# Edge-weight scaling in the first two edge-network layers: broadcast fp32 rows read from DRAM in place of a ones-matmul into PSUM

A Trainium2 kernel in raw Bass, reviewed for correctness before it was run.

## The reference

~~~python
import numpy as np
import jax
import jax.numpy as jnp
def _softmax(x, axis=-1):
    return jax.nn.softmax(x, axis=axis)
def _gelu(x):
    return jax.nn.gelu(x, approximate=True)
def _silu(x):
    return jax.nn.silu(x)
def _sigmoid(x):
    return jax.nn.sigmoid(x)
def _layernorm(x, axis=-1, eps=1e-05):
    m = jnp.mean(x, axis=axis, keepdims=True)
    v = jnp.var(x, axis=axis, keepdims=True)
    return (x - m) / jnp.sqrt(v + eps)
def _scatter_add(tgt, idx, src, axis=0):
    return tgt.at[idx].add(src)
def _segment_sum(src, seg, n):
    return jax.ops.segment_sum(src, seg, n)
kernel_name = 'mk_gnn_preln_d2_gnn_r64_2a3422'
def setup_inputs(seed: int=0):
    np.random.seed(seed)
    _w = jnp.asarray
    def _rec_inputs():
        import jax
        import jax.numpy as jnp
        _gk = jax.random.key(seed)
        x = -0.0003713 + 1 * jax.random.normal(jax.random.fold_in(_gk, 1), (100000, 128), jnp.float32)
        src = jax.random.randint(jax.random.fold_in(_gk, 2), (50000,), 0, 100000, jnp.int32)
        dst = jax.random.randint(jax.random.fold_in(_gk, 3), (50000,), 0, 100000, jnp.int32)
        _o = jnp.argsort(dst, stable=True)
        src = src[_o]
        dst = dst[_o]
        edge_weight = jax.random.uniform(jax.random.fold_in(_gk, 12), (50000,), jnp.float32, 0.0, 0.999998)
        return (x, src, dst, edge_weight)
    x, src, dst, edge_weight = _rec_inputs()
    def _L0_gnn_setup():
        import jax, jax.numpy as jnp
        import numpy as np
        NEG_SLOPE = 0.2
        EPS = 1e-16
        N_NODES = 100000
        N_EDGES = 25000
        CHANNELS = 128
        M_LAYERS = 3
        def _gat_conv(x, src, dst, W, a_src, a_dst, b, n_nodes):
            h = x @ W
            s = h @ a_src
            d = h @ a_dst
            e = s[src] + d[dst]
            e = jnp.where(e > 0, e, NEG_SLOPE * e)
            e_max = jax.ops.segment_max(e, dst, num_segments=n_nodes)
            e_max = jnp.where(jnp.isfinite(e_max), e_max, 0.0)
            w = jnp.exp(e - e_max[dst])
            denom = jax.ops.segment_sum(w, dst, num_segments=n_nodes)
            alpha = w / (denom[dst] + EPS)
            out = jax.ops.segment_sum(alpha[:, None] * h[src], dst, num_segments=n_nodes)
            return out + b
        key = jax.random.key(seed)
        k1, k2, k3, k4, k5 = jax.random.split(key, 5)
        x = jax.random.normal(k1, (N_NODES, CHANNELS), dtype=jnp.float32)
        edge_index = jax.random.randint(k2, (2, N_EDGES), 0, N_NODES, dtype=jnp.int64)
        Ws = jax.random.normal(k3, (M_LAYERS, CHANNELS, CHANNELS), dtype=jnp.float32) / np.sqrt(CHANNELS)
        att_src = jax.random.normal(k4, (M_LAYERS, CHANNELS), dtype=jnp.float32) / np.sqrt(CHANNELS)
        att_dst = jax.random.normal(k5, (M_LAYERS, CHANNELS), dtype=jnp.float32) / np.sqrt(CHANNELS)
        bias = jnp.zeros((M_LAYERS, CHANNELS), dtype=jnp.float32)
        return {'x': x, 'edge_index': edge_index, 'Ws': Ws, 'att_src': att_src, 'att_dst': att_dst, 'bias': bias}
    _L0_gnn_all = _L0_gnn_setup()
    _L0_gnn_in = {k: v for k, v in _L0_gnn_all.items() if k in ('Ws', 'att_src', 'att_dst', 'bias')}
    del _L0_gnn_all
    def _L1_gnn_setup():
        import jax, jax.numpy as jnp
        import numpy as np
        N = 50000
        E = 12500
        D = 128
        def _glorot(key, shape):
            fan_in = shape[0]
            return jax.random.normal(key, shape, dtype=jnp.float32) * (1.0 / np.sqrt(fan_in))
        def _gnn_layer(edge_index, x, edge_attr, norm, We, be, Wn, bn):
            src, dst = (edge_index[0], edge_index[1])
            parts = [x[src], x[dst]]
            if edge_attr is not None:
                parts.append(edge_attr)
            e = jax.nn.relu(jnp.concatenate(parts, axis=-1) @ We + be)
            msg = e * norm[:, None] if norm is not None else e
            agg = jax.ops.segment_sum(msg, dst, num_segments=x.shape[0])
            x_new = jax.nn.relu(jnp.concatenate([x, agg], axis=-1) @ Wn + bn)
            return (x_new, e)
        key = jax.random.key(seed)
        ks = jax.random.split(key, 16)
        inp = {'edge_index': jax.random.randint(ks[0], (2, E), 0, N, dtype=jnp.int64), 'z': jax.random.normal(ks[1], (N, D), dtype=jnp.float32), 'norm': jax.random.uniform(ks[2], (E,), dtype=jnp.float32), 'We0': _glorot(ks[3], (2 * D, D)), 'be0': jnp.zeros((D,), jnp.float32), 'Wn0': _glorot(ks[4], (2 * D, D)), 'bn0': jnp.zeros((D,), jnp.float32), 'We1': _glorot(ks[5], (3 * D, D)), 'be1': jnp.zeros((D,), jnp.float32), 'Wn1': _glorot(ks[6], (2 * D, D)), 'bn1': jnp.zeros((D,), jnp.float32), 'We2': _glorot(ks[7], (3 * D, D)), 'be2': jnp.zeros((D,), jnp.float32), 'Wn2': _glorot(ks[8], (2 * D, D)), 'bn2': jnp.zeros((D,), jnp.float32)}
        return inp
    _L1_gnn_all = _L1_gnn_setup()
    _L1_gnn_in = {k: v for k, v in _L1_gnn_all.items() if k in ('We0', 'be0', 'Wn0', 'bn0', 'We1', 'be1', 'Wn1', 'bn1', 'We2', 'be2', 'Wn2', 'bn2')}
    del _L1_gnn_all
    return {'x': x, 'src': src, 'dst': dst, 'edge_weight': edge_weight, 'L0_gnn_Ws': _L0_gnn_in['Ws'], 'L0_gnn_att_src': _L0_gnn_in['att_src'], 'L0_gnn_att_dst': _L0_gnn_in['att_dst'], 'L0_gnn_bias': _L0_gnn_in['bias'], 'L1_gnn_We0': _L1_gnn_in['We0'], 'L1_gnn_be0': _L1_gnn_in['be0'], 'L1_gnn_Wn0': _L1_gnn_in['Wn0'], 'L1_gnn_bn0': _L1_gnn_in['bn0'], 'L1_gnn_We1': _L1_gnn_in['We1'], 'L1_gnn_be1': _L1_gnn_in['be1'], 'L1_gnn_Wn1': _L1_gnn_in['Wn1'], 'L1_gnn_bn1': _L1_gnn_in['bn1'], 'L1_gnn_We2': _L1_gnn_in['We2'], 'L1_gnn_be2': _L1_gnn_in['be2'], 'L1_gnn_Wn2': _L1_gnn_in['Wn2'], 'L1_gnn_bn2': _L1_gnn_in['bn2']}
def reference(x, src, dst, edge_weight, L0_gnn_Ws, L0_gnn_att_src, L0_gnn_att_dst, L0_gnn_bias, L1_gnn_We0, L1_gnn_be0, L1_gnn_Wn0, L1_gnn_bn0, L1_gnn_We1, L1_gnn_be1, L1_gnn_Wn1, L1_gnn_bn1, L1_gnn_We2, L1_gnn_be2, L1_gnn_Wn2, L1_gnn_bn2):
    import jax
    import jax.numpy as jnp
    def _L0_gnn_ref(x, edge_index, Ws, att_src, att_dst, bias):
        import jax, jax.numpy as jnp
        import numpy as np
        NEG_SLOPE = 0.2
        EPS = 1e-16
        N_NODES = 100000
        N_EDGES = 25000
        CHANNELS = 128
        M_LAYERS = 3
        def _gat_conv(x, src, dst, W, a_src, a_dst, b, n_nodes):
            h = x @ W
            s = h @ a_src
            d = h @ a_dst
            e = s[src] + d[dst]
            e = jnp.where(e > 0, e, NEG_SLOPE * e)
            e_max = jax.ops.segment_max(e, dst, num_segments=n_nodes)
            e_max = jnp.where(jnp.isfinite(e_max), e_max, 0.0)
            w = jnp.exp(e - e_max[dst])
            denom = jax.ops.segment_sum(w, dst, num_segments=n_nodes)
            alpha = w / (denom[dst] + EPS)
            out = jax.ops.segment_sum(alpha[:, None] * h[src], dst, num_segments=n_nodes)
            return out + b
        n = x.shape[0]
        loop = jnp.arange(n, dtype=edge_index.dtype)
        src = jnp.concatenate([edge_index[0], loop])
        dst = jnp.concatenate([edge_index[1], loop])
        for m in range(Ws.shape[0]):
            x = x + jax.nn.sigmoid(_gat_conv(x, src, dst, Ws[m], att_src[m], att_dst[m], bias[m], n))
        return x
    def _L1_gnn_ref(edge_index, z, norm, We0, be0, Wn0, bn0, We1, be1, Wn1, bn1, We2, be2, Wn2, bn2):
        import jax, jax.numpy as jnp
        import numpy as np
        N = 50000
        E = 12500
        D = 128
        def _glorot(key, shape):
            fan_in = shape[0]
            return jax.random.normal(key, shape, dtype=jnp.float32) * (1.0 / np.sqrt(fan_in))
        def _gnn_layer(edge_index, x, edge_attr, norm, We, be, Wn, bn):
            src, dst = (edge_index[0], edge_index[1])
            parts = [x[src], x[dst]]
            if edge_attr is not None:
                parts.append(edge_attr)
            e = jax.nn.relu(jnp.concatenate(parts, axis=-1) @ We + be)
            msg = e * norm[:, None] if norm is not None else e
            agg = jax.ops.segment_sum(msg, dst, num_segments=x.shape[0])
            x_new = jax.nn.relu(jnp.concatenate([x, agg], axis=-1) @ Wn + bn)
            return (x_new, e)
        x, edge_attr = _gnn_layer(edge_index, z, None, norm, We0, be0, Wn0, bn0)
        x, edge_attr = _gnn_layer(edge_index, x, edge_attr, norm, We1, be1, Wn1, bn1)
        x, edge_attr = _gnn_layer(edge_index, x, edge_attr, norm, We2, be2, Wn2, bn2)
        return x
    edge_index = jnp.stack([src, dst])
    h = jnp.maximum(_layernorm(x, axis=-1), 0.0)
    x = x + _L0_gnn_ref(h, edge_index, L0_gnn_Ws, L0_gnn_att_src, L0_gnn_att_dst, L0_gnn_bias)
    h = jnp.maximum(_layernorm(x, axis=-1), 0.0)
    x = x + _L1_gnn_ref(edge_index, h, edge_weight, L1_gnn_We0, L1_gnn_be0, L1_gnn_Wn0, L1_gnn_bn0, L1_gnn_We1, L1_gnn_be1, L1_gnn_Wn1, L1_gnn_bn1, L1_gnn_We2, L1_gnn_be2, L1_gnn_Wn2, L1_gnn_bn2)
    return x
_drawn_inputs = setup_inputs
def setup_inputs(seed=0):
    import zlib
    import numpy as np
    out = dict(_drawn_inputs(seed))
    spreads = {'L0_gnn_bias': (0.0, 0.549),
     'L1_gnn_be0': (0.0, 0.8),
     'L1_gnn_bn0': (0.0, 0.8),
     'L1_gnn_be1': (0.0, 0.8),
     'L1_gnn_bn1': (0.0, 2.0),
     'L1_gnn_be2': (0.0, 2.0),
     'L1_gnn_bn2': (0.0, 2.0)}
    factors = {'edge_weight': 4.354,
     'L0_gnn_att_src': 6.411,
     'L0_gnn_att_dst': 55.159,
     'L1_gnn_We0': 3.938,
     'L1_gnn_We1': 3.498,
     'L1_gnn_We2': 3.83}
    for name, (base, spread) in spreads.items():
        noise = np.random.default_rng([zlib.crc32(name.encode()), seed]).standard_normal(out[name].shape)
        drawn = base * np.exp(spread * noise) if base else spread * noise
        out[name] = jnp.asarray(drawn.astype(out[name].dtype))
    for name, factor in factors.items():
        out[name] = (out[name] * factor).astype(out[name].dtype)
    return out
~~~

## The kernel before

This version passed the check below.

Parts that the change does not touch are left out, as marked.

~~~python
import numpy as np
import concourse.bass as bass
from concourse import mybir
from contextlib import ExitStack
N = 100000
E = 50000
C = 128
P = 128
U = 4
GE = -(-E // (P * U))
EP = GE * P * U
NB = GE * U * 2
BJ = 7
BP = NB // BJ
ROWS = EP + NB + N
NODE0 = EP + NB
GN = N // (P * U)
MG = 4
MU = MG * U
NM = -(-N // (P * MU))
GT = NM * MG
LP = (N - (NM - 1) * P * MU) // MU
TAIL = N - GN * P * U
TP, TU = 80, 2
MAPP, MAPN = 125, 800
UN = 20
MR = UN // MG
SG = 7
FIRST = 32
ER, ED = 16, 13
assert MAPP * MAPN == N and TP * TU == TAIL and BP * BJ == NB and BP <= P and (NM - 1) * P * MU + LP * MU == N and LP <= P and GE % SG == 0
LAYERS = 3
SKIP = 1 << 18
FAR = 1.0e30
EPS = 1e-5
SLOPE = 0.2
NEWTON = 3
LN_LAG, NSC = 16, 3
NF = 8
MW = NF
DSTI, OUTL, OUTF, LASTS, FIRSTS, LASTM = range(6)
MAPPED = (LASTS, FIRSTS)
UE = 6
UX = 4
class Turn:
# ... lines 46 to 50 left out
    def count(self, more=1):
        return self.value(self.c + more, self.un)
    def uses(self, more=1, each=16, since=0, before=0):
        first = since + (self.slot - since) % self.un
        return self.value(((self.c - first) // self.un + before + more) * each, each)
# ... lines 56 to 59 left out
    def at(self, size):
        return self.value((self.c - self.base) * size, self.un * size)
def pipeline(eng, groups, work, un, base=0):
    low = min(lag for lag, _ in work)
    work = [(lag - low, fn) for lag, fn in work]
# ... lines 65 to 88 left out
def after_dma(eng, sem, g, each=16, since=0):
    if g.i is not None or g.c - since >= g.un:
        eng.wait_ge(sem, g.uses(0, each, since))
def after_dma_of(eng, sems, g, back, each=16, since=0):
    if g.i is not None or g.c - since >= back:
        old = g.before(back)
        eng.wait_ge(sems[old.slot], old.uses(1, each, since))
def after_both(eng, other, g, shift, same):
    n = g.c + shift
# ... lines 98 to 108 left out
def build(nc, x, edges, edge_w, dst_rows, src_lookups, bnd_rows, bnd_cols, bnd_numbers, slot_numbers, node_numbers,
# ... lines 110 to 112 left out
    ALU, ACT = mybir.AluOpType, mybir.ActivationFunctionType
    V, S, T, Q = nc.vector, nc.scalar, nc.tensor, nc.gpsimd
    ds = bass.ds
    NT = GE * U
    def dram(name, shape, dt=f32):
        return nc.dram_tensor(name, shape, dt, kind="Internal").ap()
    tables = [dram("table0", [N, C])] + [dram(f"table{l}", [ROWS, C]) for l in range(1, 2 * LAYERS)]
    own0 = dram("own0", [EP, C])
    raw_rows = dram("raw_rows", [EP, C])
    mid_rows = dram("mid_rows", [EP, C])
    records = dram("records", [GE, P, U * NF])
    node_map = dram("node_map", [N, MW], i32)
    lookups = dram("lookups", [GE, P, U, MW], i32)
    keep_rows = dram("keep_rows", [1, EP + U * P], u8)
    keep_floats = dram("keep_floats", [1, EP + U * P])
    far_rows = dram("far_rows", [NT, P])
    tile_fars = dram("tile_fars", [1, NT])
    dots = dram("dots", [2, EP])
    own_scalars = [dram(f"own_scalars{k}", [NT, P]) for k in range(2)]
    decays = dram("decays", [NT, P])
    not_owner = dram("not_owner", [1, EP + U * P], bf16)
    norm_rows = dram("norm_rows", [GE, 3, U * P], bf16)
    edge_feats = dram("edge_feats", [GE, C, U * P])
    with ExitStack() as ctx:
        def sb(name, shape, dt=f32, c=None):
            return (c or ctx).enter_context(nc.sbuf_tensor(name, shape, dt))
        settled = {}
        in_phase = []
        def sem(name):
            in_phase.append(nc.alloc_semaphore(name=name))
            return in_phase[-1]
        def end_phase(done=None):
            done = list(in_phase if done is None else done)
            nc.clear_and_free_semaphores(done)
            in_phase[:] = [s for s in in_phase if not any(s is d for d in done)]
            nc.all_engine_barrier()
        def settle(eng):
            if eng.engine not in settled:
                settled[eng.engine] = nc.alloc_semaphore(name=f"settled_{len(settled)}")
# ... lines 152 to 154 left out
        banks = [ctx.enter_context(nc.psum_tensor(f"bank{k}", [P, U, P], f32)) for k in range(8)]
# ... lines 156 to 176 left out
        with ExitStack() as c1:
# ... lines 178 to 189 left out
            tmp = sb("tmp", [P, 3, NT], f32, c1)
            rec = sb("rec", [P, NT, NF], f32, c1)
            row_i = sb("row_i", [GE, U * P], i32, c1)
            row_f = sb("row_f", [GE, U * P], f32, c1)
            before = sb("before", [GE, 1], f32, c1)
            before_i = sb("before_i", [GE, 1], i32, c1)
            keep8 = sb("keep8", [GE + 1, U * P], u8, c1)
            keep_f = sb("keep_f", [GE + 1, U * P], f32, c1)
            negs = sb("negs", [GE + 1, U * P], bf16, c1)
            slot_row = sb("slot_row", [GE, U * P], f32, c1)
            norm_row = sb("norm_row", [GE, U * P], f32, c1)
            norm_part = sb("norm_part", [GE, 3, U * P], bf16, c1)
            first_slot = sb("first_slot", [GE, U * P], f32, c1)
            in_row = sb("in_row", [GE, U * P], f32, c1)
            all_kept = sb("all_kept", [GE, U * P], f32, c1)
            far_row = sb("far_row", [GE, U * P], f32, c1)
            tile_kept = sb("tile_kept", [GE, U, P], f32, c1)
            tile_far = sb("tile_far", [GE, U], f32, c1)
            carries = sb("carries", [1, 2, GE], f32, c1)
            open_first = sb("open_first", [1, GE + 1], f32, c1)
            opened = sb("opened", [GE, 1], f32, c1)
            nothing = sb("nothing", [BP, BJ, C], f32, c1)
            f_dst, f_nxt, f_clip = edge_f[:, 0, :], edge_f[:, 2, :], edge_f[:, 3, :]
            rec_i = rec[:, :, :].bitcast(i32)
            kf = keep_f[0:GE, :]
# ... lines 215 to 217 left out
            for l, (a, b) in enumerate(((We0, Wn0), (We1, Wn1), (We2, Wn2))):
                consts += [(we[l][:, :, :], a.rearrange("(k p) c -> p k c", p=C)),
                           (wn[l][:, :, :], b.rearrange("(k p) c -> p k c", p=C))]
            edge_loads = [(edge_i[:, :, :], edges), (wcol[:, :], edge_w), (slots[:, :], slot_numbers),
                          (row_i[:, :], dst_rows.rearrange("g u e -> g (u e)")),
                          (before_i[1:GE, :], dst_rows[0:GE - 1, U - 1, P - 1:P])]
            mark = {}
            with nc.Block() as block:
                @block.vector
                def _(v):
# ... lines 228 to 259 left out
                    seen()
                    do(V.tensor_tensor(kf[:, 1:U * P], row_f[:, 1:U * P], row_f[:, 0:U * P - 1], ALU.is_equal))
                    do(V.tensor_tensor(kf[:, 0:1], row_f[:, 0:1], before[:, :], ALU.is_equal))
                    v.wait_ge(s_tr, 2)
                    do(V.tensor_copy(slot_row[:, :], flat_banks[2][0:GE, :]))
                    do(V.tensor_copy(norm_row[:, :], flat_banks[3][0:GE, :]))
                    seen()
                    do(V.tensor_copy(keep8[0:GE, :], kf))
                    do(V.tensor_scalar(negs[0:GE, :], kf, -FAR, None, ALU.mult))
                    do(V.tensor_scalar(in_row[:, :], kf, -1.0, 1.0, ALU.mult, ALU.add))
                    do(V.tensor_tensor_scan(all_kept[:, :], kf, kf, 1.0, ALU.mult, ALU.mult))
                    do(V.tensor_copy(norm_part[:, 0, :], norm_row[:, :]))
                    seen()
                    do(V.tensor_scalar(far_row[:, :], in_row[:, :], -FAR, None, ALU.mult))
                    do(V.tensor_tensor(in_row[:, :], in_row[:, :], slot_row[:, :], ALU.mult))
                    for k in (1, 2):
                        do(V.tensor_tensor(norm_row[:, :], norm_row[:, :], norm_part[:, k - 1, :], ALU.subtract))
                        seen()
                        do(V.tensor_copy(norm_part[:, k, :], norm_row[:, :]))
                        seen()
                    do(V.tensor_tensor_scan(first_slot[:, :], kf, in_row[:, :], 0.0, ALU.mult, ALU.add))
                    mark["rows"] = n[0]
                    for u in range(U):
                        of = keep_f[0:GE, u * P:(u + 1) * P]
                        do(V.tensor_tensor_scan(tile_kept[:, u, :], of, of, 1.0, ALU.mult, ALU.mult))
# ... lines 285 to 379 left out
                def _(sp):
# ... lines 381 to 385 left out
                        sp.dma_start(*edge_loads[-1]).then_inc(s_el, 16)
                    for to, of in consts:
                        sp.dma_start(to, of).then_inc(s_cl, 16)
                    sp.wait_ge(s_dv, mark["map"])
                    sp.dma_start(node_map.rearrange("(p n) w -> p n w", p=MAPP), map_rows[:, :, :]).then_inc(s_st, 16)
                    sp.wait_ge(s_dv, mark["unused"])
                    for l in range(1, 2 * LAYERS):
                        sp.dma_start(tables[l][EP:NODE0, :].rearrange("(j p) c -> p j c", p=BP), nothing[:, :, :])\
                          .then_inc(s_st, 16)
                    sp.wait_ge(s_dv, mark["rows"])
                    sp.dma_start(norm_rows.rearrange("g k e -> g (k e)"),
                                 norm_part[:, :, :].rearrange("g k e -> g (k e)")).then_inc(s_st, 16)
                    sp.dma_start(keep_rows.rearrange("a (g e) -> (a g) e", e=U * P), keep8[:, :]).then_inc(s_st, 16)
                    sp.dma_start(keep_floats.rearrange("a (g e) -> (a g) e", e=U * P), keep_f[:, :]).then_inc(s_st, 16)
                    sp.dma_start(not_owner.rearrange("a (g e) -> (a g) e", e=U * P), negs[:, :]).then_inc(s_st, 16)
                    sp.dma_start(far_rows.rearrange("(g u) e -> g (u e)", u=U), far_row[:, :]).then_inc(s_st, 16)
                    sp.wait_ge(s_dv, mark["fars"])
                    sp.dma_start(tile_fars.rearrange("a (g u) -> (a g) u", u=U), tile_far[:, :]).then_inc(s_st, 16)
                    sp.wait_ge(s_dv, mark["records"])
                    sp.dma_start(records.rearrange("g p w -> p g w"),
                                 rec[:, :, :].rearrange("p (g u) f -> p g (u f)", u=U)).then_inc(s_st, 16)
                    sp.wait_ge(s_st, 16 * (2 * LAYERS + 7))
        end_phase()
        def norm_sems(name):
            return {k: sem(f"{name}_{k}") for k in ("stats", "moments", "var", "root", "rstd", "shift", "done")}
# ... lines 411 to 449 left out
        with ExitStack() as c2:
            def ring(name, n):
                return Ring([sb(f"{name}{k}", [P, U, C], f32, c2) for k in range(n)])
            def macro_tiles(name, shape):
# ... lines 454 to 483 left out
            LAG_P, LAG_B = [7, 9, 11], [9, 11, 13]
            LAG_ZP, LAG_ZB = [23, 24, 25], [24, 25, 26]
            with nc.Block() as block:
# ... lines 487 to 512 left out
                def _(q):
# ... lines 514 to 521 left out
                    def gather_x(g):
                        b = g.slot
                        q.wait_ge(p_es[b], g.uses())
                        settle(q)
                        after_dma(q, p_rs[b], g)
# ... lines 527 to 538 left out
                    def store_x(g):
                        b = g.slot
                        q.wait_ge(p_gx[b], g.uses(1, 16 * U))
                        settle(q)
                        q.dma_start(slot_rows(raw_rows, g), edge_rows[b][:, :, :]).then_inc(p_rs[b], 16)
# ... lines 544 to 546 left out
                    def load_src(g):
                        after_dma(q, p_lk[g.slot], g, 16 * U)
                        settle(q)
                        q.dma_start(gi[g.slot][:, :], src_lookups[ds(g.at(1), 1), :, :].rearrange(
                            "a p u -> (a p) u")).then_inc(p_gi[g.slot], 16)
                    def look_up(g):
                        b = g.slot
                        q.wait_ge(p_gi[b], g.uses())
                        settle(q)
                        after_dma(q, p_ls[b], g)
# ... lines 557 to 561 left out
                    def store_lookups(g):
                        b = g.slot
                        q.wait_ge(p_lk[b], g.uses(1, 16 * U))
                        settle(q)
                        q.dma_start(lookups[ds(g.at(1), 1), :, :, :].rearrange("a p u w -> (a p) u w"),
# ... lines 567 to 572 left out
                def _(pe):
                    def enter(bank, of, ready, copied, made):
                        def fn(g):
                            p = parts(g)
# ... lines 577 to 623 left out
                def _(a):
                    def apply(k_, done, rows, to, landed, entered):
# ... lines 626 to 637 left out
                        return fn
                    def enter(bank, to, made, copied, used, back):
                        def fn(g):
                            p = parts(g)
# ... lines 642 to 670 left out
                def _(v):
# ... lines 672 to 677 left out
                    def stats(k_, rows, loaded):
                        def fn(g):
                            t = st[(g.c // MG + k_ * LN_LAG // MG) % 2]
                            if loaded and opens(g):
                                v.wait_ge(loaded[(g.c // MG) % MR], macro(g).uses())
                            if not loaded:
                                v.wait_ge(d_rw[2], g.count())
# ... lines 685 to 692 left out
                    def scales(g):
                        if not closes(g):
                            return
                        S_ = g.c // MG
# ... lines 697 to 793 left out
        def edges_pass(first_rows, first_gathered):
# ... lines 795 to 799 left out
            with ExitStack() as c2:
# ... lines 801 to 805 left out
                with nc.Block() as block:
                    @block.sync
                    def _(sp):
                        def load(g):
                            ready(sp, done, g - ER + 1)
                            sp.dma_start(rows[g % ER][:, :, :], group_rows(raw_rows, g)).then_inc(ld[g % ER], 16)
                        def store(g):
                            sp.wait_ge(done, g + 1)
# ... lines 814 to 826 left out
                    def _(v):
# ... lines 828 to 835 left out
                        def stats(g):
                            landed(v, ld, g)
                            for u in range(U):
                                norm(V.bn_stats(st[g // SG % 2][:, g % SG * U + u, :], rows[g % ER][:, u, :]))
                        def scales(g):
                            if g not in ends:
                                return
# ... lines 843 to 874 left out
                        def copy_dots(g):
                            v.wait_ge(dotted, g + 1)
                            left(v, ds_, g)
                            V.tensor_copy(dt[g % 2][:, :], flat_banks[2 + g % 2][0:2, :]).then_inc(out_ready, 1)
                        flat(GE, [(4, newton), (5, newton), (6, newton), (6, shifts), (ED + 3, copy_dots), (3, stats), (3, scales)])
                    @block.scalar
                    def _(a):
# ... lines 882 to 891 left out
                        def copy(g):
                            a.wait_ge(turned, g + 1)
                            ready(a, dotted, g - 1)
                            S.activation(hT[g % 2][:, :], flat_banks[g % 2], ACT.Copy).then_inc(copied, 1)
                        flat(GE, [(ED, apply), (ED + 1, copy)])
                    @block.tensor
# ... lines 898 to 920 left out
        def gat_pass(l, rows_before, gathered_before):
            last_layer = l == LAYERS - 1
            ends = [(S_ + 1) * SG - 1 for S_ in range(GE // SG)]
            XR, OR = FIRST if l == 0 else 20, 9
            G0 = len(rows_before)
            XN = SG + 5 if last_layer else 4
# ... lines 927 to 941 left out
            with ExitStack() as c2:
# ... lines 943 to 956 left out
                ST = SG * U
# ... lines 958 to 974 left out
                with nc.Block() as block:
                    @block.vector
                    def _(v):
# ... lines 978 to 1150 left out
                        def stats(g):
                            s, i = g // SG, g % SG * U
                            v.wait_ge(new, g + 1)
                            for u in range(U):
                                norm(V.bn_stats(st[s % 2][:, i + u, :], xn[g % XN][:, u, :]))
                        def scales(g):
                            if g not in ends:
                                return
# ... lines 1159 to 1192 left out
                    def _(sp):
# ... lines 1194 to 1233 left out
                        def load_decays(g):
                            sp.wait_ge(decay_st, 16 * (g // SG + 1))
                            ready(sp, summed, g - 3)
                            sp.dma_start(gb[g % 4][:, :], decays[g * U:(g + 1) * U, :].rearrange("(a u) e -> a (u e)", a=1)
                                         .broadcast_to([P, U * P])).then_inc(gl[g % 4], 16)
                        def load_own(g):
                            ready(sp, new, g - OR + 1)
# ... lines 1241 to 1249 left out
                        def load_records(g):
# ... lines 1251 to 1253 left out
                            if s >= 2:
                                sp.wait_ge(norm_step, marks["scales", s - 2])
                            with nc.allow_non_contiguous_dma("records of a chain's groups"):
                                sp.dma_start(es[s % 2][:, :, :, :].rearrange("p g u f -> p g (u f)"),
# ... lines 1258 to 1375 left out
                    def _(a):
# ... lines 1377 to 1391 left out
                        def gate(g):
                            a.wait_ge(product, g + 1)
                            ready(a, new, g - 1)
                            S.activation(th[g % 2][:, :, :], banks[2 + g % 2][:, :, :], ACT.Tanh, scale=0.5).then_inc(tanh, 1)
                        def weights(g):
                            if g not in ends:
                                return
# ... lines 1399 to 1404 left out
                        def copy_back(g):
                            a.wait_ge(back, g + 1)
                            ready(a, dotted, g - 1)
                            S.activation(nT[g % 2][:, :], flat_banks[4], ACT.Copy).then_inc(copied, 1)
                        def copy_dots(g):
                            a.wait_ge(dotted, g + 1)
                            left(a, dl, g)
                            S.activation(dt[g % 2][:, :], flat_banks[5][0:2, :], ACT.Copy).then_inc(dots_out, 1)
                        def normalise(g):
                            s = g // SG
                            if g % SG == 0:
                                a.wait_ge(norm_step, marks["scales", s])
                            left(a, ns, g)
                            for u in range(U):
# ... lines 1419 to 1425 left out
        def net_pass(l):
            L = LAYERS + l
# ... lines 1428 to 1436 left out
            masked, mid_t, mid_c, gained, added, back = (sem(f"n{l}_{k}") for k in (
                "mid_masked", "mid_transposed", "mid_propagated", "node_relu", "added", "back"))
            def group(g):
                return g.at(1) if up else GE - 1 - g.at(1)
            def first_edge(g):
                return g.at(P * U) if up else (GE - 1) * P * U - g.at(P * U)
            def slots_of(t, g):
                return t[ds(first_edge(g), P * U), :].rearrange("(p u) c -> p u c", p=P)
            def in_order(ap):
                return ap if up else ap[:, ::-1]
            def kept(g):
                return in_order(km[g][:, :])
            def carry(ap):
                return ap[:, P * U - 1:P * U] if up else ap[:, 0:1]
            with ExitStack() as c2:
                def ring(name, n, shape=(P, U, P), dt=f32):
                    return Ring([sb(f"n{l}_{name}{k}", list(shape), dt, c2) for k in range(n)])
                gi, xs, xd = ring("gi", UE, (P, U, MW), i32), ring("xs", UE), ring("xd", UE)
                n3 = ring("n3", UE, (3, P * U), bf16)
                m7 = ring("m7", UE, (3 + U, P), bf16)
                km = ring("km", UE, (P, P * U), u8)
                ea = ring("ea", UE, (P, P * U)) if l else None
                sT, dT = ring("sT", 3, (P, P * U)), ring("dT", UE, (P, P * U))
                eT, mT, aT = ring("eT", 3, (P, P * U)), ring("mT", 2, (P, P * U)), ring("aT", 3, (P, P * U))
                xn = ring("xn", 3)
                es, eo = (ring(k, UE, (P, U, NF)) if last_layer else None for k in ("es", "eo"))
                xm = ring("xm", UE) if last_layer else None
                mid, yT, oT = (ring(k, 3, (P, P * U)) if last_layer else None for k in ("midT", "yT", "oT"))
                per_load = 16 * (3 + (not last_layer))
                NR = 1 if last_layer else 2
                def bank_of(k, g):
                    return banks[k + g.c % 2]
                def flat_of(k, g):
                    return flat_banks[k + g.c % 2]
                def norm_of(g):
                    return flat_banks[4 + g.c % NR]
                with nc.Block() as block:
                    @block.sync
                    def _(sp):
                        sp.wait_ge(ones, UE)
                        def load_indices(g):
                            after(sp, src_t, g, UE)
                            settle(sp)
                            sp.dma_start(gi[g][:, :, :], lookups[ds(group(g), 1), :, :, :].rearrange(
                                "a p u w -> (a p) u w")).then_inc(ix[g.slot], 16)
                        def load(g):
                            b = g.slot
                            after(sp, node, g, UE)
                            settle(sp)
                            if last_layer:
                                after(sp, mid_c, g, UE)
                                settle(sp)
                            sp.dma_start(xd[g][:, :, :], slots_of(tables[L], g)).then_inc(ld[b], 16)
                            sp.dma_start(n3[g][:, :], norm_rows[ds(group(g), 1), :, :].rearrange("a k e -> (a k) e"))\
                              .then_inc(ld[b], 16)
                            sp.dma_start(km[g][:, :], keep_rows[:, ds(first_edge(g) + (0 if up else 1), P * U)]
                                         .broadcast_to([P, P * U])).then_inc(ld[b], 16)
                            if not last_layer:
                                sp.dma_start(m7[g][3:3 + U, :], not_owner[:, ds(first_edge(g) + (1 if up else 0), P * U)]
                                             .rearrange("a (u e) -> (a u) e", u=U)).then_inc(ld[b], 16)
                            if l:
                                sp.dma_start(ea[g][:, :], edge_feats[ds(group(g), 1), :, :].rearrange("a c e -> (a c) e"))\
                                  .then_inc(ef[b], 16)
                        def load_mid(g):
                            after(sp, mid_t, g, UE)
                            settle(sp)
                            sp.dma_start(es[g][:, :, :], records[ds(group(g), 1), :, :].rearrange("a p w -> (a p) w"))\
                              .then_inc(me[g.slot], 16)
                            sp.dma_start(xm[g][:, :, :], slots_of(mid_rows, g)).then_inc(me[g.slot], 16)
                        def load_slots(g):
                            after_dma(sp, sc[g.slot], g, 16 * U)
                            settle(sp)
                            sp.dma_start(eo[g][:, :, :], records[ds(group(g), 1), :, :].rearrange("a p w -> (a p) w"))\
                              .then_inc(oe[g.slot], 16)
                        def store_feats(g):
                            sp.wait_ge(relu, g.count())
                            settle(sp)
                            sp.dma_start(edge_feats[ds(group(g), 1), :, :].rearrange("a c e -> (a c) e"), eT[g][:, :])\
                              .then_inc(fs[g.slot], 16)
                        def store_rows(g):
                            sp.wait_ge(rows, g.count())
                            settle(sp)
                            sp.dma_start(slots_of(tables[L + 1], g), xn[g][:, :, :]).then_inc(rs[g.slot], 16)
                        pipeline(sp, GE, [(0, load_indices), (2, load)]
                                 + ([(4, load_mid), (10, load_slots)] if last_layer else [(6, store_feats), (8, store_rows)]), UE)
# ... lines 1522 to 1526 left out
                    def _(q):
                        def gather(g):
                            b = g.slot
                            q.wait_ge(ix[b], g.uses())
                            settle(q)
                            after(q, src_t, g, UE)
# ... lines 1533 to 1538 left out
                        def scatter(g):
                            q.wait_ge(oe[g.slot], g.uses())
                            settle(q)
                            q.wait_ge(rows, g.count())
                            settle(q)
                            for u in range(U):
                                q.indirect_dma_start(
                                    out=out, out_offset=bass.IndirectOffsetOnAxis(
                                        ap=eo[g][:, u, OUTF:OUTF + 1].bitcast(i32), axis=0),
                                    in_=xn[g][:, u, :], in_offset=None,
                                    bounds_check=N - 1, oob_is_err=False).then_inc(sc[g.slot], 16)
                        pipeline(q, GE, [(1, gather)] + ([(12, scatter)] if last_layer else []), UE)
                        if last_layer:
# ... lines 1552 to 1554 left out
                    def _(pe):
                        def enter(g):
                            b = g.slot
                            pe.wait_ge(ld[b], g.uses(1, per_load))
                            after(pe, own_c, g)
                            for u in range(U):
                                last = T.transpose(banks[1][:, u, :], xd[g][:, u, :], ident[:, :])
                            last.then_inc(own_t, 1)
                            pe.wait_ge(gx[b], g.uses(1, 16 * U))
                            after(pe, src_c, g)
                            for u in range(U):
                                last = T.transpose(banks[0][:, u, :], xs[g][:, u, :], ident[:, :])
                            last.then_inc(src_t, 1)
                        def edges(g):
                            to = flat_of(2, g)
                            pe.wait_ge(src_c, g.count())
                            after(pe, relu, g, 2)
                            T.matmul(to, lhsT=we[l][:, 0, :], rhs=sT[g][:, :], start=True, stop=False)
                            if l:
                                pe.wait_ge(ef[g.slot], g.uses())
                                T.matmul(to, lhsT=we[l][:, 2, :], rhs=ea[g][:, :], start=False, stop=False)
                            pe.wait_ge(own_c, g.count())
                            T.matmul(to, lhsT=we[l][:, 1, :], rhs=dT[g][:, :], start=False, stop=True).then_inc(edge, 1)
                        def weights(g):
                            after(pe, msg, g, NR)
                            T.matmul(norm_of(g), lhsT=ones3[:, :], rhs=n3[g][:, :], start=True, stop=True)\
                             .then_inc(norm, 1)
                        def nodes(g):
                            to = bank_of(6, g)
                            pe.wait_ge(total, g.count())
                            after(pe, rows, g, 2)
                            T.matmul(to[:, :, :], lhsT=m7[g][:, :], rhs=brow7[l][:, :, :], start=True, stop=False,
                                     skip_group_check=True)
                            for u in range(U):
                                e = slice(u * P, (u + 1) * P)
                                T.matmul(to[:, u, :], lhsT=dT[g][:, e], rhs=wn[l][:, 0, :], start=False, stop=False,
                                         skip_group_check=True)
# ... lines 1592 to 1600 left out
                        def last_nodes(g):
                            pe.wait_ge(total, g.count())
                            after(pe, gained, g)
                            T.matmul(flat_banks[6], lhsT=wn[l][:, 0, :], rhs=dT[g][:, :], start=True, stop=False)
                            T.matmul(flat_banks[6], lhsT=wn[l][:, 1, :], rhs=aT[g][:, :], start=False, stop=True)\
                             .then_inc(node, 1)
                        def turn_back(g):
                            pe.wait_ge(added, g.count())
                            after(pe, rows, g)
                            for u in range(U):
                                last = T.transpose(banks[7][:, u, :], oT[g][:, u * P:(u + 1) * P], ident[:, :])
                            last.then_inc(back, 1)
                        if last_layer:
                            pipeline(pe, GE, [(4, enter), (7, last_nodes), (5, edges), (5, weights), (7, enter_mid), (10, turn_back)], UE)
                        else:
                            pipeline(pe, GE, [(4, enter), (5, weights), (7, nodes), (5, edges)], UE)
                    @block.scalar
                    def _(a):
                        def copy_src(g):
                            a.wait_ge(src_t, g.count())
                            after(a, edge, g, 3)
                            S.activation(sT[g][:, :], flat_banks[0], ACT.Copy).then_inc(src_c, 1)
                        def relu_edges(g):
                            if not last_layer:
                                after_dma_of(a, fs, g, 3)
                            a.wait_ge(edge, g.count())
                            after(a, msg, g, 3)
                            S.activation(eT[g][:, :], flat_of(2, g), ACT.Relu, bias=edge_b[:, l:l + 1]).then_inc(relu, 1)
                        def relu_rows(g):
                            after_dma_of(a, rs, g, 3)
                            a.wait_ge(node, g.count())
                            S.activation(xn[g][:, :, :], bank_of(6, g)[:, :, :], ACT.Relu).then_inc(rows, 1)
                        def mask_mid(g):
                            a.wait_ge(me[g.slot], g.uses(1, 32))
                            settle(a)
                            for u in range(U):
                                last = S.activation(xm[g][:, u, :], xm[g][:, u, :], ACT.Copy, scale=es[g][:, u, LASTM:LASTM + 1])
                            last.then_inc(masked, 1)
                        def gain(g):
                            a.wait_ge(node, g.count())
                            after(a, added, g, 3)
                            S.activation(yT[g][:, :], flat_banks[6], ACT.Relu, bias=node_b[:, l:l + 1]).then_inc(gained, 1)
                        def last_rows(g):
                            after_dma_of(a, sc, g, 3, 16 * U)
                            a.wait_ge(back, g.count())
                            S.activation(xn[g][:, :, :], banks[7][:, :, :], ACT.Copy).then_inc(rows, 1)
                        if last_layer:
                            pipeline(a, GE, [(4, copy_src), (6, mask_mid), (8, gain), (5, relu_edges), (11, last_rows)], UE)
                        else:
                            pipeline(a, GE, [(4, copy_src), (7, relu_rows), (5, relu_edges)], UE)
                    @block.vector
                    def _(v):
                        for k in range(UE):
                            V.memset(m7.buffers[k][:, :], 1.0).then_inc(ones, 1)
                        def begins(g):
                            return g.i is None and g.c == 0
                        def propagate(g):
                            v.wait_ge(own_t, g.count())
                            after(v, node, g, UE)
                            after(v, own_c, g)
                            V.tensor_tensor_scan(in_order(dT[g][:, :]), kept(g), in_order(flat_banks[1]),
                                                 0.0 if begins(g) else carry(dT[g.before(1)]), ALU.mult, ALU.add)\
                             .then_inc(own_c, 1)
                        def messages(g):
                            v.wait_ge(relu, g.count())
                            v.wait_ge(norm, g.count())
                            V.tensor_tensor(mT[g][:, :], norm_of(g), eT[g][:, :], ALU.mult).then_inc(msg, 1)
                        def totals(g):
                            v.wait_ge(msg, g.count())
                            after(v, node, g, 3)
                            after(v, total, g)
                            V.tensor_tensor_scan(in_order(aT[g][:, :]), kept(g), in_order(mT[g][:, :]),
                                                 0.0 if begins(g) else carry(aT[g.before(1)]), ALU.mult, ALU.add)\
                             .then_inc(total, 1)
                        def propagate_mid(g):
                            v.wait_ge(mid_t, g.count())
                            after(v, added, g, 2)
                            after(v, mid_c, g)
                            V.tensor_tensor_scan(in_order(mid[g][:, :]), kept(g), in_order(flat_banks[5]),
                                                 0.0 if begins(g) else carry(mid[g.before(1)]), ALU.mult, ALU.add)\
                             .then_inc(mid_c, 1)
                        def add_mid(g):
# ... lines 1683 to 1685 left out
                            V.tensor_tensor(oT[g][:, :], yT[g][:, :], mid[g][:, :], ALU.add).then_inc(added, 1)
                        pipeline(v, GE, [(4, propagate), (6, messages), (6, totals)]
                                 + ([(8, propagate_mid), (9, add_mid)] if last_layer else []), UE)
            end_phase()
        with ExitStack() as c3:
            first_rows = of_ring("g0_xs", FIRST, c=c3)
            first_gathered = [nc.alloc_semaphore(name=f"g0_gathered{k}") for k in range(FIRST)]
# ... lines 1693 to 1699 left out
_RUNS = "x edges edge_w dst_rows src_lookups bnd_rows bnd_cols bnd_numbers slot_numbers node_numbers tail_numbers " \
# ... lines 1701 to 1738 left out
def kernel(**inputs):
# ... lines 1740 to 1745 left out
    for name in _RUNS:
        a = laid[name]
        arrays[f"in_{name}_dram"] = a
        args.append(nc.dram_tensor(f"in_{name}_dram", a.shape, _mybir.dt.from_np(a.dtype), kind="ExternalInput").ap())
    args.append(nc.dram_tensor("out_0_dram", (N, C), _mybir.dt.from_np(np.dtype("float32")), kind="ExternalOutput").ap())
# ... lines 1751 to 1754 left out
~~~

## The change

In the first two layers of the second network, the per-edge weight no longer goes through TensorE as three bf16 parts summed by a ones matmul. The setup phase stores the fp32 weights as `scale_rows`. Each group's row is loaded broadcast over 128 partitions into `sc_rows`, and VectorE multiplies it directly with the edge features. This takes one matmul per group off TensorE and one PSUM operand off VectorE. The last layer keeps the matmul path with a single bank.

~~~diff
--- before.py
+++ after.py
@@ -131,8 +131,9 @@
     own_scalars = [dram(f"own_scalars{k}", [NT, P]) for k in range(2)]
     decays = dram("decays", [NT, P])
     not_owner = dram("not_owner", [1, EP + U * P], bf16)
     norm_rows = dram("norm_rows", [GE, 3, U * P], bf16)
+    scale_rows = dram("scale_rows", [GE, U * P])
     edge_feats = dram("edge_feats", [GE, C, U * P])
     with ExitStack() as ctx:
         def sb(name, shape, dt=f32, c=None):
             return (c or ctx).enter_context(nc.sbuf_tensor(name, shape, dt))
@@ -198,8 +199,9 @@
             negs = sb("negs", [GE + 1, U * P], bf16, c1)
             slot_row = sb("slot_row", [GE, U * P], f32, c1)
             norm_row = sb("norm_row", [GE, U * P], f32, c1)
             norm_part = sb("norm_part", [GE, 3, U * P], bf16, c1)
+            scale_row = sb("scale_row", [GE, U * P], f32, c1)
             first_slot = sb("first_slot", [GE, U * P], f32, c1)
             in_row = sb("in_row", [GE, U * P], f32, c1)
             all_kept = sb("all_kept", [GE, U * P], f32, c1)
             far_row = sb("far_row", [GE, U * P], f32, c1)
@@ -268,8 +270,9 @@
                     do(V.tensor_scalar(negs[0:GE, :], kf, -FAR, None, ALU.mult))
                     do(V.tensor_scalar(in_row[:, :], kf, -1.0, 1.0, ALU.mult, ALU.add))
                     do(V.tensor_tensor_scan(all_kept[:, :], kf, kf, 1.0, ALU.mult, ALU.mult))
                     do(V.tensor_copy(norm_part[:, 0, :], norm_row[:, :]))
+                    do(V.tensor_copy(scale_row[:, :], norm_row[:, :]))
                     seen()
                     do(V.tensor_scalar(far_row[:, :], in_row[:, :], -FAR, None, ALU.mult))
                     do(V.tensor_tensor(in_row[:, :], in_row[:, :], slot_row[:, :], ALU.mult))
                     for k in (1, 2):
@@ -394,8 +397,9 @@
                           .then_inc(s_st, 16)
                     sp.wait_ge(s_dv, mark["rows"])
                     sp.dma_start(norm_rows.rearrange("g k e -> g (k e)"),
                                  norm_part[:, :, :].rearrange("g k e -> g (k e)")).then_inc(s_st, 16)
+                    sp.dma_start(scale_rows[:, :], scale_row[:, :]).then_inc(s_st, 16)
                     sp.dma_start(keep_rows.rearrange("a (g e) -> (a g) e", e=U * P), keep8[:, :]).then_inc(s_st, 16)
                     sp.dma_start(keep_floats.rearrange("a (g e) -> (a g) e", e=U * P), keep_f[:, :]).then_inc(s_st, 16)
                     sp.dma_start(not_owner.rearrange("a (g e) -> (a g) e", e=U * P), negs[:, :]).then_inc(s_st, 16)
                     sp.dma_start(far_rows.rearrange("(g u) e -> g (u e)", u=U), far_row[:, :]).then_inc(s_st, 16)
@@ -1451,9 +1455,10 @@
             with ExitStack() as c2:
                 def ring(name, n, shape=(P, U, P), dt=f32):
                     return Ring([sb(f"n{l}_{name}{k}", list(shape), dt, c2) for k in range(n)])
                 gi, xs, xd = ring("gi", UE, (P, U, MW), i32), ring("xs", UE), ring("xd", UE)
-                n3 = ring("n3", UE, (3, P * U), bf16)
+                n3 = ring("n3", UE, (3, P * U), bf16) if last_layer else None
+                sc_rows = None if last_layer else ring("scales", UE, (P, P * U))
                 m7 = ring("m7", UE, (3 + U, P), bf16)
                 km = ring("km", UE, (P, P * U), u8)
                 ea = ring("ea", UE, (P, P * U)) if l else None
                 sT, dT = ring("sT", 3, (P, P * U)), ring("dT", UE, (P, P * U))
@@ -1462,15 +1467,14 @@
                 es, eo = (ring(k, UE, (P, U, NF)) if last_layer else None for k in ("es", "eo"))
                 xm = ring("xm", UE) if last_layer else None
                 mid, yT, oT = (ring(k, 3, (P, P * U)) if last_layer else None for k in ("midT", "yT", "oT"))
                 per_load = 16 * (3 + (not last_layer))
-                NR = 1 if last_layer else 2
                 def bank_of(k, g):
                     return banks[k + g.c % 2]
                 def flat_of(k, g):
                     return flat_banks[k + g.c % 2]
                 def norm_of(g):
-                    return flat_banks[4 + g.c % NR]
+                    return flat_banks[4]
                 with nc.Block() as block:
                     @block.sync
                     def _(sp):
                         sp.wait_ge(ones, UE)
@@ -1486,10 +1490,14 @@
                             if last_layer:
                                 after(sp, mid_c, g, UE)
                                 settle(sp)
                             sp.dma_start(xd[g][:, :, :], slots_of(tables[L], g)).then_inc(ld[b], 16)
-                            sp.dma_start(n3[g][:, :], norm_rows[ds(group(g), 1), :, :].rearrange("a k e -> (a k) e"))\
-                              .then_inc(ld[b], 16)
+                            if last_layer:
+                                sp.dma_start(n3[g][:, :], norm_rows[ds(group(g), 1), :, :].rearrange("a k e -> (a k) e"))\
+                                  .then_inc(ld[b], 16)
+                            else:
+                                sp.dma_start(sc_rows[g][:, :], scale_rows[ds(group(g), 1), :].broadcast_to([P, P * U]))\
+                                  .then_inc(ld[b], 16)
                             sp.dma_start(km[g][:, :], keep_rows[:, ds(first_edge(g) + (0 if up else 1), P * U)]
                                          .broadcast_to([P, P * U])).then_inc(ld[b], 16)
                             if not last_layer:
                                 sp.dma_start(m7[g][3:3 + U, :], not_owner[:, ds(first_edge(g) + (1 if up else 0), P * U)]
@@ -1575,9 +1583,9 @@
                                 T.matmul(to, lhsT=we[l][:, 2, :], rhs=ea[g][:, :], start=False, stop=False)
                             pe.wait_ge(own_c, g.count())
                             T.matmul(to, lhsT=we[l][:, 1, :], rhs=dT[g][:, :], start=False, stop=True).then_inc(edge, 1)
                         def weights(g):
-                            after(pe, msg, g, NR)
+                            after(pe, msg, g)
                             T.matmul(norm_of(g), lhsT=ones3[:, :], rhs=n3[g][:, :], start=True, stop=True)\
                              .then_inc(norm, 1)
                         def nodes(g):
                             to = bank_of(6, g)
@@ -1612,9 +1620,9 @@
                             last.then_inc(back, 1)
                         if last_layer:
                             pipeline(pe, GE, [(4, enter), (7, last_nodes), (5, edges), (5, weights), (7, enter_mid), (10, turn_back)], UE)
                         else:
-                            pipeline(pe, GE, [(4, enter), (5, weights), (7, nodes), (5, edges)], UE)
+                            pipeline(pe, GE, [(4, enter), (7, nodes), (5, edges)], UE)
                     @block.scalar
                     def _(a):
                         def copy_src(g):
                             a.wait_ge(src_t, g.count())
@@ -1662,10 +1670,14 @@
                                                  0.0 if begins(g) else carry(dT[g.before(1)]), ALU.mult, ALU.add)\
                              .then_inc(own_c, 1)
                         def messages(g):
                             v.wait_ge(relu, g.count())
-                            v.wait_ge(norm, g.count())
-                            V.tensor_tensor(mT[g][:, :], norm_of(g), eT[g][:, :], ALU.mult).then_inc(msg, 1)
+                            if last_layer:
+                                v.wait_ge(norm, g.count())
+                                V.tensor_tensor(mT[g][:, :], norm_of(g), eT[g][:, :], ALU.mult).then_inc(msg, 1)
+                            else:
+                                v.wait_ge(ld[g.slot], g.uses(1, per_load))
+                                V.tensor_tensor(mT[g][:, :], sc_rows[g][:, :], eT[g][:, :], ALU.mult).then_inc(msg, 1)
                         def totals(g):
                             v.wait_ge(msg, g.count())
                             after(v, node, g, 3)
                             after(v, total, g)
~~~

## The check

The check is the build for the chip, then a run in the instruction-level simulator with its race detector on. The run must end, and the outputs must be finite and agree with the reference within bounds. The ways it can end:

A. it passes
B. a data race: two accesses to the same memory (SBUF, PSUM or DRAM) that nothing orders, a PSUM bank conflict among them
C. a semaphore race: a wait that different increments can meet, or an increment or clear that is not ordered with a wait and can change what the wait sees
D. deadlock or hang: instructions wait on each other for ever, whether the build finds the cycle, the simulator stops, or the run times out
E. NaN or inf turns up in an output or on the way
F. wrong values: finite, but they differ from the reference by more than the check allows
G. a read of memory that was never written or still holds another tile's data, or an access out of bounds
H. the build refuses the kernel: no space, an operand or instruction that the hardware rules do not allow, or a check of the builder such as low-precision accumulation
I. the chip stops the program with an error

## The review, before the run

**Setup stores and `s_st` (least trusted).** The sync block of the setup phase ends with `sp.wait_ge(s_st, 16 * (2 * LAYERS + 7))`, which is 16 × 13 = 208. The stores that increment `s_st` before the change are:
- `node_map`: 1
- `tables[l][EP:NODE0, :]` for l = 1..5: 5
- `norm_rows`, `keep_rows`, `keep_floats`, `not_owner`, `far_rows`: 5
- `tile_fars`: 1
- `records`: 1

That is 13, so the old wait was exact. The change adds `sp.dma_start(scale_rows[:, :], scale_row[:, :]).then_inc(s_st, 16)`, making 14 stores and a full count of 224. The diff does not touch the wait.

At 208 one whole store's worth of increments may be outstanding. The last store issued is `records`, 128 × 98 runs of 128 bytes, and it is the natural straggler. The shortfall is not tied to one DMA either. The Trainium skill's DMA page says DMAs on one queue are not ordered in completion, and that only the full count shows that all the data has landed. Different sets of increments can therefore meet this wait.

What follows is `end_phase()`, which calls `nc.clear_and_free_semaphores(done)` and then `nc.all_engine_barrier()`. The barrier orders engines, and no line shown makes it wait for a DMA in flight. `s_st` is cleared while up to 16 increments are still to come, and the freed semaphore may be handed to a later phase. Later reads of `records` may have lost their ordering too, but the wait and the clear come first.

**Setup compute.** `V.tensor_copy(scale_row[:, :], norm_row[:, :])` sits before the `seen()` that precedes the in-place subtraction on `norm_row`, so it copies the unsplit weight. It goes through `do`, and `mark["rows"] = n[0]` is taken later, so the store waits for it. Safe.

**`ld` counts.** For layers 0 and 1, `per_load` = 16 × 4 = 64, and four DMAs increment `ld[b]`: `xd`, `sc_rows`, `km`, `m7`. The last layer has three and 48. The new `v.wait_ge(ld[g.slot], g.uses(1, per_load))` matches this count.

**Reuse of `sc_rows`.** `load` waits `after(sp, node, g, UE)`. The `node` increment follows `pe.wait_ge(total, g.count())`, and `totals` waits for `msg`. So VectorE has finished reading the slot, and has passed its `ld` wait, before the reload. Safe.

**`mT` and `eT`.** `relu` still guards `eT`, and `after(a, msg, g, 3)` still guards its reuse. `mT` has two slots. `totals` waits for the previous `total`, so the slot is free when it is written again. Safe.

**PSUM.** `norm_of` is now always bank 4. It is used only in the last layer, where `NR` was already 1. `after(pe, msg, g)` with its one-step default keeps that protection. Layers 0 and 1 no longer call `weights`, and no remaining VectorE wait there needs `norm`. No deadlock.

**Shapes and order.** `scale_rows[ds(group(g), 1), :].broadcast_to([P, P * U])` gives [128, 512] with the same group index as `norm_rows`. Edges stay in natural order within the group, as before. Both SBUF inputs of the multiply start at partition 0.

**Space.** Six 2 KiB slots replace six 1 KiB slots in layers 0 and 1, a net 6 KiB per partition. The last layer's rings were already larger. Setup gains 2 KiB.

**Numerics.** One fp32 weight replaces the sum of three bf16 parts, which is no less accurate.

The network-layer rewrite holds. The setup wait is one store short, immediately before its semaphore is cleared.

Chances: A 4%, B 12%, C 78%, D 1%, E 1%, F 1%, G 1%, H 2%, I 0%.

Forecast: C

## The result

The version failed with a semaphore race.

~~~text
SemaphoreRace: SP (I-278) waits for semaphore $107 setup_stored >= 208, which can be met by SP (I-256) (incremented it to 16), SP (I-258) (incremented it to 32), SP (I-259) (incremented it to 48), SP (I-260) (incremented it to 64), SP (I-261) (incremented it to 80), SP (I-262) (incremented it to 96), SP (I-264) (incremented it to 112), SP (I-265) (incremented it to 128), SP (I-266) (incremented it to 144), SP (I-267) (incremented it to 160), SP (I-268) (incremented it to 176), SP (I-269) (incremented it to 192), SP (I-271) (incremented it to 208) and also by SP (I-258) (incremented it to 32), SP (I-259) (incremented it to 48), SP (I-260) (incremented it to 64), SP (I-261) (incremented it to 80), SP (I-262) (incremented it to 96), SP (I-264) (incremented it to 112), SP (I-265) (incremented it to 128), SP (I-266) (incremented it to 144), SP (I-267) (incremented it to 160), SP (I-268) (incremented it to 176), SP (I-269) (incremented it to 192), SP (I-271) (incremented it to 208), SP (I-273) (incremented it to 224): on hardware the wait may pass after either.
~~~

## The repair

A later version passed the same check. Against the failing version:

~~~diff
--- before.py
+++ after.py
@@ -402,19 +402,19 @@
                     sp.dma_start(keep_rows.rearrange("a (g e) -> (a g) e", e=U * P), keep8[:, :]).then_inc(s_st, 16)
                     sp.dma_start(keep_floats.rearrange("a (g e) -> (a g) e", e=U * P), keep_f[:, :]).then_inc(s_st, 16)
                     sp.dma_start(not_owner.rearrange("a (g e) -> (a g) e", e=U * P), negs[:, :]).then_inc(s_st, 16)
                     sp.dma_start(far_rows.rearrange("(g u) e -> g (u e)", u=U), far_row[:, :]).then_inc(s_st, 16)
                     sp.wait_ge(s_dv, mark["fars"])
                     sp.dma_start(tile_fars.rearrange("a (g u) -> (a g) u", u=U), tile_far[:, :]).then_inc(s_st, 16)
                     sp.wait_ge(s_dv, mark["records"])
                     sp.dma_start(records.rearrange("g p w -> p g w"),
                                  rec[:, :, :].rearrange("p (g u) f -> p g (u f)", u=U)).then_inc(s_st, 16)
-                    sp.wait_ge(s_st, 16 * (2 * LAYERS + 7))
+                    sp.wait_ge(s_st, 16 * (2 * LAYERS + 8))
         end_phase()
         def norm_sems(name):
             return {k: sem(f"{name}_{k}") for k in ("stats", "moments", "var", "root", "rstd", "shift", "done")}
         def norm_tiles(c, tag, n, u):
             return [dict(st=sb(f"{tag}_st{k}", [P, u, 6], f32, c), mv=sb(f"{tag}_mv{k}", [P, u, 2], f32, c),
                          sc=sb(f"{tag}_sc{k}", [P, 4, u], f32, c)) for k in range(n)]
         def norm_vector_a(v, z, t, rows, n, p, u):
             for k in range(u):
                 last = V.bn_stats(t["st"][0:p, k, :], rows[0:p, k, :])
~~~

## Why

The fault is a count in the setup phase. The change adds one store on the sync engine:

`sp.dma_start(scale_rows[:, :], scale_row[:, :]).then_inc(s_st, 16)`

It leaves the wait that ends the block as it was:

`sp.wait_ge(s_st, 16 * (2 * LAYERS + 7))`

With `LAYERS = 3` the wait asks for 16 × 13 = 208. In code order the stores that increment `s_st` are now `node_map` (1), the five `tables[l][EP:NODE0, :]` (6), `norm_rows` (7), `scale_rows` (8), `keep_rows` (9), `keep_floats` (10), `not_owner` (11), `far_rows` (12), `tile_fars` (13) and `records` (14). The full count is 224. Before the change there were 13 stores, and 208 was exact.

The tool message lists these stores in the same order. I-256 is `node_map`, I-258 to I-262 are the five table stores, and I-264 to I-269 are the six row stores, with `scale_rows` second at I-265. I-271 is `tile_fars` and I-273 is `records`. The gaps at 257, 263, 270 and 272 fit the four `s_dv` waits printed between the stores.

The first set in the message runs from I-256 to I-271. It reaches 208 with `records` missing. The second set drops I-256, the `node_map` store, and ends at I-273, which is counted to 224. Any thirteen of the fourteen stores give 208, so the wait at I-278 does not say which stores are done. That is why it is reported as a wait that different increments can meet.

At least two things depend on this wait. `end_phase()` follows it and calls `nc.clear_and_free_semaphores(done)`, so `s_st`, if it is allocated with `sem` in the lines left out, could be cleared with up to 16 increments still to come. Later phases also read what these stores write: `load_records`, on GpSimd in the next phase, reads `records`. No other line shown waits on `s_st`. The report names only the wait. What would follow a late increment or an early read was not run.

The repair changes one number to `16 * (2 * LAYERS + 8)`, which is 224 and equals 14 × 16. Only all fourteen stores together can now meet the wait. When it passes, every increment has arrived, and the clear comes after all of them. This cures the fault, because the wait again means that all the stores are complete. The other lines of the repair's diff are context.

The rest of the change has nothing to do with the failure, because the repair leaves it alone and the version passes. That covers the `sc_rows` ring, the new `ld` wait in `messages`, the removal of `weights` from the first two layers' pipeline, and the fixed bank 4 in `norm_of`.

The evidence does not settle which store would finish last on a chip, or whether any value would come out wrong.

## On a chip

Yes, it could do harm: the Trainium skill's DMA page says DMAs on one queue need not complete in issue order and that only the full semaphore count shows that all the data has landed. With the wait 16 short, the phase could end and `s_st` be cleared while a store is in flight, so a later phase could read stale rows or a late increment could land on a cleared and freed semaphore. This rests on that page and on the order of the code; no chip run is shown.

## The review in hindsight

The forecast was right. The deciding step was counting every store on `s_st` instead of stopping at the new pipeline code: "That is 13, so the old wait was exact", then 14 stores and 224 against an unchanged 208. The review then treated the shortfall as a matter of which thirteen stores arrive first, writing "Different sets of increments can therefore meet this wait", and the message says the same. That moved the choice from a plain data race on `records` to a semaphore race.

Calling `records` the natural straggler was a guess that the argument did not need. The message shows one set without `records` and another without the first store. The clearances of `ld`, `sc_rows`, bank 4 and space agree with the repaired version, which keeps all that code and passes.

## What to carry to other kernels

When a change adds or removes a DMA that increments a shared semaphore, recount all the increments and compare the total with every wait on that semaphore, above all a wait with a literal count at the end of a phase. A wait below the total of the increments that may have been issued by then can be met by different subsets of the DMAs, if the later ones were issued without a wait for the earlier, because completion need not follow issue order. Check it first where the semaphore is cleared or freed right after the wait, and look for the count outside the lines the change touches.
